# A change to a kernel

A Trainium2 kernel in raw Bass. Each change is traced through the code before it is run; then its result is given, and at the end why.

## The inputs

From the reference program:

~~~python
kernel_name = 'mk_seq_postln_d2_jaxref_r8_6ba805'
~~~

The reference program's inputs, by name, type and shape:

~~~text
L0_attn_inputs: float32 [16, 256, 128]
L0_attn_ln1_g: float32 [128]
L0_attn_ln1_b: float32 [128]
L0_attn_ln2_g: float32 [128]
L0_attn_ln2_b: float32 [128]
L0_attn_tm_mix_k: float32 [128]
L0_attn_tm_mix_v: float32 [128]
L0_attn_tm_mix_r: float32 [128]
L0_attn_tm_Wk: float32 [128, 128]
L0_attn_tm_Wv: float32 [128, 128]
L0_attn_tm_Wr: float32 [128, 128]
L0_attn_time_decay: float32 [128]
L0_attn_time_first: float32 [128]
L0_attn_Wo: float32 [128, 128]
L0_attn_cm_mix_k: float32 [128]
L0_attn_cm_mix_r: float32 [128]
L0_attn_cm_Wk: float32 [128, 512]
L0_attn_cm_Wv: float32 [512, 128]
L0_attn_cm_Wr: float32 [128, 128]
L0_ffn_router_w: float32 [128, 8]
L0_ffn_router_b: float32 [8]
L0_ffn_w1: float32 [8, 128, 1024]
L0_ffn_b1: float32 [8, 1024]
L0_ffn_w2: float32 [8, 512, 128]
L0_ffn_b2: float32 [8, 128]
L1_attn_W_qkv: float32 [128, 384]
L1_attn_qn_w: float32 [128]
L1_attn_kn_w: float32 [128]
L1_attn_W_out: float32 [128, 128]
L1_attn_b_out: float32 [128]
L1_ffn_gamma_x: float32 [128]
L1_ffn_gamma_slot: float32 [128]
L1_ffn_slot_embeds: float32 [8, 64, 128]
L1_ffn_w1: float32 [128, 512]
L1_ffn_w2: float32 [512, 128]
~~~

## The kernel

This version passes the check below. Parts that the changes do not touch are left out, as marked.

~~~python
from contextlib import ExitStack
import concourse.bass as bass
from concourse import mybir
ALU = mybir.AluOpType
ACT = mybir.ActivationFunctionType
F32 = mybir.dt.float32
BF16 = mybir.dt.bfloat16
I32 = mybir.dt.int32
AX = mybir.AxisListType.X
P = 128
U = 2
C_IDENT, C_UPPER, C_BLOCK, C_HEADS = 0, 128, 256, 384
# ... lines 13 to 15 left out
class Chain:
    def __init__(self, eng, sem, turn=0, per_turn=0):
        self.eng, self.sem, self.turn, self.per_turn, self.n = eng, sem, turn, per_turn, 0
    def step(self, ins):
        ins.then_inc(self.sem, 1)
        self.n += 1
        return self.n
    def wait(self, n=None):
        n = self.n if n is None else n
        self.eng.wait_ge(self.sem, self.turn * self.per_turn + n if self.per_turn else n)
# ... lines 26 to 30 left out
def two_layer_kernel(nc, x_in, vecs_in, rows_in, consts_in, w, out):
    SEQ, T, D = x_in.shape
# ... lines 33 to 37 left out
    E, _, GLU = w["w1"].shape
    XH = GLU // 2
    XC = XH // P
# ... lines 41 to 54 left out
    with ctx:
# ... lines 56 to 85 left out
        GC = GLU // P
# ... lines 87 to 127 left out
        NEG_W, U_PLUS_W, MINUS_U_W = decay[:, 0:1], decay[:, 1:2], decay[:, 2:3]
# ... lines 129 to 140 left out
        def bufs(name, shape, dt=F32, scope=rw):
            return [sb(f"{name}{u}", shape, dt, scope) for u in range(U)]
# ... lines 143 to 152 left out
        normed2 = bufs("normed2", [P, NT, D])
        normed3 = bufs("normed3", [P, NT, D])
        h1_cols = bufs("h1_cols", [P, T + 1])
# ... lines 156 to 172 stand in the diff
        x01 = bufs("x01", [P, NT, D])
        k_relu = bufs("k_relu", [P, HC, T])
        k_sq = bufs("k_sq", [P, HC, T])
        rc_tanh = bufs("rc_tanh", [P, NT, D])
        gated = bufs("gated", [P, NT, D])
# ... lines 178 to 184 stand in the diff
        logits = sb("logits", [P, TURN_TILES, E], scope=rw)
        best = sb("best", [P, TURN_TILES], scope=rw)
        candidate = sb("candidate", [P, TURN_TILES, E], scope=rw)
# ... lines 188 to 225 left out
        pool_slots = sem("pool_slots", rwkv_sems)
        borders_set = sem("borders_set", rwkv_sems)
        vec_n = sem("vec_n", rwkv_sems)
# ... lines 229 to 234 stand in the diff
            return ap.rearrange("p (j d) -> p j d", d=D)
        FULL = "NMCR"
        def follows(turn):
# ... lines 238 to 250 left out
        def bufs(name, shape, dt=F32, scope=ex):
            return [sb(f"{name}{u}", shape, dt, scope) for u in range(U)]
# ... lines 253 to 293 left out
            def step(parts, s, h):
                for u in range(U):
                    if "S" in parts and u < pairs_of(parts, "S"):
                        sp.wait_ge(y_rows_ready[u], s + 2)
                        sp.dma_start(sorted_y[bass.ds((s * U + u) * P, P), :], y_rows[u][:, :]
                                     ).then_inc(y_stored[u], 16)
                    if "W" in parts and not (isinstance(s, int) and (s + 3) * U + u >= USED_TILES):
                        settle(sp, lin_ready[u], s + 2, sp_passed)
                        load_w1(s + 3, (h + 1) % 2, u)
# ... lines 303 to 322 left out
            def step(parts, i, h):
                s = i * 2 + h
                for u in range(U):
                    if "S" in parts and u < pairs_of(parts, "S"):
                        e2 = expert_of(s, u)
                        pe.wait_ge(hidden_ready[u], s + 1)
                        pe.wait_ge(y_rows_ready[u], s + 1)
                        dst = bank(u, 3, 0, D)
                        for c in range(XC):
                            last = pe.matmul(dst, hidden[u][:, c, :], w2[:, bass.ds(e2, 1), c, :].squeeze(1),
                                             start=(c == 0), stop=(c == XC - 1))
                        last.then_inc(down_ready[u], 1)
                    if "F" in parts and u < pairs_of(parts, "F"):
                        parity = (h + 1) % 2
                        pe.wait_ge(w1_loaded[parity][u], (i + (h + 1) // 2) * 16 + 16)
                        pe.wait_ge(xg_cols_ready[u], s + 2)
                        for k, first, done in ((2, XC, gate_in_ready), (1, 0, lin_ready)):
                            for c in range(XC):
                                lo = (first + c) * P
                                last = pe.matmul(bank(u, k, c * P, (c + 1) * P),
                                                 w1[parity][u][:, lo:lo + P], xg_cols[u][:, :],
                                                 start=True, stop=True)
                            last.then_inc(done[u], 1)
                    if u == 0 and "T" in parts:
                        for v in range(U):
                            pe.wait_ge(xg_loaded[h][v], i * 16 + 32)
                            if "F" in parts:
                                pe.wait_ge(xg_cols_ready[v], s + 2)
                            pe.transpose(bank(v, 0, 0, P), xg[h][v][:, :], ident).then_inc(xg_turned[v], 1)
# ... lines 352 to 358 left out
        def experts_scalar(act):
            def step(parts, i, h):
                s = i * 2 + h
                for u in range(U):
                    if "F" in parts and u < pairs_of(parts, "F"):
                        e1 = act.value_load(tile_expert[0:1, bass.ds((s + 1) * U + u, 1)], min_val=0, max_val=E - 1)
                        act.wait_ge(gate_in_ready[u], s + 2)
                        for c in range(XC):
                            act.activation(gate[u][:, c, :], bank(u, 2, c * P, (c + 1) * P), ACT.Sigmoid,
                                           bias=b1_cols[:, bass.ds(e1 * GC + XC + c, 1)]
                                           ).then_inc(gate_ready[u], 1)
                    if "T" in parts:
                        act.wait_ge(xg_turned[u], s + 3)
                        if "F" in parts:
                            act.wait_ge(lin_ready[u], s + 2)
                        act.activation(xg_cols[u][:, :], bank(u, 0, 0, P), ACT.Copy).then_inc(xg_cols_ready[u], 1)
# ... lines 375 to 380 left out
        def experts_vector(dve):
            def step(parts, i, h):
                s = i * 2 + h
                for u in range(U):
                    if "S" in parts and u < pairs_of(parts, "S"):
                        e2 = dve.value_load(tile_expert[0:1, bass.ds(s * U + u, 1)], min_val=0, max_val=E - 1)
                        dve.wait_ge(down_ready[u], s + 1)
                        dve.wait_ge(y_stored[u], s * 16 + 16)
                        dve.tensor_tensor(y_rows[u][:, :], bank(u, 3, 0, D),
                                          b2_rows[:, bass.ds(e2, 1), :].squeeze(1), ALU.add
                                          ).then_inc(y_rows_ready[u], 1)
                    if "F" in parts and u < pairs_of(parts, "F"):
                        e1 = dve.value_load(tile_expert[0:1, bass.ds((s + 1) * U + u, 1)], min_val=0, max_val=E - 1)
                        dve.wait_ge(lin_ready[u], s + 2)
                        for c in range(XC):
                            dve.wait_ge(gate_ready[u], (s + 1) * XC + c + 1)
                            last = dve.scalar_tensor_tensor(hidden[u][:, c, :], bank(u, 1, c * P, (c + 1) * P),
                                                            b1_cols[:, bass.ds(e1 * GC + c, 1)], gate[u][:, c, :],
                                                            ALU.add, ALU.mult)
                        last.then_inc(hidden_ready[u], 1)
# ... lines 401 to 407 left out
            c.wait(c.step(dve.tensor_tensor(of_expert[:, :, :], first_of[:, :].unsqueeze(2).to_broadcast(wide),
                                            preference.unsqueeze(1).to_broadcast(wide), ALU.is_equal)))
            c.wait(c.step(dve.tensor_tensor(of_expert[:, :, :], of_expert[:, :, :],
                                            moved[:, :].unsqueeze(1).to_broadcast(wide), ALU.mult)))
            c.wait(c.step(dve.tensor_reduce(moved_by[:, :], of_expert[:, :, :], AX, ALU.add)))
            dve.tensor_tensor(slot_of[:, :], place_f[:, :], moved_by[:, :], ALU.add)
# ... lines 414 to 420 left out
            def step(s, h):
                for u in range(U):
                    row = row_of(s + 4, u)
                    settle(pool, xg_turned[u], s + 3, pool_passed)
                    fetch(row, h, u)
# ... lines 426 to 442 left out
        with nc.Block() as block:
            @block.sync
            def _(sp):
# ... lines 446 to 456 left out
                def step(parts, n, m, c, r):
                    if "N" in parts:
                        for u in range(U):
                            if parts != "N":
                                sp.wait_ge(R["normed1_ready"][u], n * NT + NT)
                            sp.dma_start(x_in_rows[u][:, :, :], x_rows[bass.ds(n * U + u, 1)].squeeze(0)
                                         ).then_inc(R["x_in_loaded"][u], 16)
                    if parts == "N":
                        weights()
                    if "M" in parts:
                        for u in range(U):
                            sp.wait_ge(R["x01_ready"][u], m + 1)
                            sp.dma_start(x_res[u][:, :, :], x_rows[bass.ds(m * U + u, 1)].squeeze(0)
                                         ).then_inc(R["x_res_loaded"][u], 16)
                    if "R" in parts:
                        for u in range(U):
                            sp.wait_ge(R["normed3_ready"][u], r * NT + NT)
                            sp.dma_start(xa[:, bass.ds((r * U + u) * NT, NT), :], normed3[u][:, :, :]
                                         ).then_inc(R["xa_saved"][u], 16)
                        if follows(r) and parts != "R":
                            sp.wait_ge(scattered, r * 16 * TURN_TILES)
                        for u in range(U if parts != "R" else 0):
                            sp.dma_start(stage[u][:, :, :], normed3[u][:, :, :]).then_inc(stage_ready[u], 16)
                    if parts == "NM":
                        sp.wait_ge(zero_made, 1)
                        sp.dma_start(sorted_x[E * REGION:SORTED_ROWS, :].rearrange("(t p) d -> p t d", p=P),
                                     zeros[:, :].unsqueeze(1).to_broadcast([P, SPARE, D])).then_inc(zeroed_sem, 16)
                    if parts == "NMC":
                        sp.dma_start(b1_rows[:, :], w["b1"].rearrange("e (c f) -> (e c) f", f=P)).then_inc(rows_in_sem, 16)
                        sp.dma_start(rows[:, :, :], rows_in.partition_broadcast(P)).then_inc(rows_in_sem, 16)
                        sp.dma_start(b2_rows[:, :, :], w["b2"].partition_broadcast(P)).then_inc(rows_in_sem, 16)
                        sp.dma_start(w2[:, :, :, :], w["w2"].rearrange("e (c p) d -> p e c d", p=P)
                                     ).then_inc(expert_w_sem, 16)
                        sp.dma_start(w_qkv[:, :], w["W_qkv"]).then_inc(layer1_w_sem, 16)
                        sp.dma_start(w_out[:, :], w["W_out"]).then_inc(layer1_w_sem, 16)
                        sp.dma_start(ffn_w1[:, :], w["ffn_w1"]).then_inc(layer1_w_sem, 16)
                        sp.dma_start(ffn_w2[:, :, :], w["ffn_w2"].rearrange("(c p) d -> p c d", p=P)).then_inc(layer1_w_sem, 16)
                        sp.dma_start(slot_rows[:, :, :], w["slots"].rearrange("(c p) d -> p c d", p=P)).then_inc(layer1_w_sem, 16)
                        sp.dma_start(gx_col[:, :], rows_in[R_GX:R_GX + 1, :].rearrange("o d -> d o")).then_inc(gx_sem, 16)
# ... lines 496 to 499 left out
            def _(pe):
# ... lines 501 to 508 left out
                def step(parts, n, m, c, r):
                    def keys_and_values(u):
                        pe.wait_ge(R["h1_ready"][u], m + 1)
                        mixed_columns(bank(u, 1, 0, T), h1_cols[u], "tm_Wk", 0, D)
                        mixed_columns(bank(u, 1, T, 2 * T), h1_cols[u], "tm_Wv", 0, D
                                      ).then_inc(R["kv_ready"][u], 1)
                    def time_receptance(u):
                        pe.wait_ge(R["h1_ready"][u], m + 1)
# ... lines 517 to 520 left out
                        mixed_columns(bank(u, 3, 0, T), h1_cols[u], "tm_Wr", 0, D).then_inc(R["r_ready"][u], 1)
                    def turn_second(u):
                        pe.wait_ge(R["normed2_ready"][u], c * NT + NT)
                        pe.wait_ge(R["x01_ready"][u], c + 2)
                        turn(bank(u, 0), normed2[u], R["turned2"][u])
# ... lines 526 to 528 left out
                    def turn_first(u):
                        pe.wait_ge(R["normed1_ready"][u], n * NT + 2 * NT)
                        if "M" in parts:
                            pe.wait_ge(R["take_ready"][u], m + 1)
                        turn(bank(u, 1), normed1[u], R["turned1"][u])
                    def first_keys(u):
                        pe.wait_ge(R["h2_ready"][u], c + 1)
                        if "M" in parts:
                            pe.wait_ge(R["r_done"][u], m + 1)
# ... lines 538 to 559 left out
                    def time_mixing_out(u):
                        pe.wait_ge(R["y_ready"][u], m + 1)
# ... lines 562 to 577 left out
                    def ranks():
# ... lines 579 to 584 left out
                        for t in range(TURN_TILES):
                            rest = TURN_TILES - t
                            last = pe.matmul(dst(t + 1).rearrange("p (t e) -> p t e", e=E), ones_bf[:, :],
                                             chosen[:, t:t + 1, :].to_broadcast([P, rest, E]),
# ... lines 589 to 597 left out
                    if "M" in parts:
# ... lines 599 to 602 left out
                    if "M" in parts:
# ... lines 604 to 608 left out
                    if "M" in parts:
# ... lines 610 to 627 left out
                    if "M" in parts:
# ... lines 629 to 635 left out
                    if "M" in parts:
# ... lines 637 to 639 left out
                    if "M" in parts and "R" in parts:
# ... lines 641 to 648 left out
            def _(act):
                act.wait_ge(vecs_in_sem, 16)
                act.activation(exp_decay[:, :], vec(V_DECAY), ACT.Exp).then_inc(decay_exp, 1)
                def normalise(k, t, u, src, dst):
# ... lines 653 to 656 left out
                        act.wait_ge(stage_ready[u], t * 16 + 16)
                    for j in range(NT):
                        act.activation(dst[u][:, j, :], src[u][:, j, :], ACT.Identity,
# ... lines 660 to 685 stand in the diff
                                       bias=vec(V_B2), scale=vec(V_G2)).then_inc(R["h2_ready"][u], 1)
                    def first_columns(u):
                        act.wait_ge(R["turned1"][u], n + 1)
                        act.activation(h1_cols[u][:, 1:T + 1], bank(u, 1, 0, T), ACT.Identity,
                                       bias=vec(V_B1), scale=vec(V_G1)).then_inc(R["h1_ready"][u], 1)
# ... lines 691 to 694 left out
                    def time_gate(u):
                        act.wait_ge(R["r_ready"][u], m + 1)
                        act.activation(r_tanh[u][:, :], bank(u, 3, 0, T), ACT.Tanh, scale=0.5
                                       ).then_inc(R["r_done"][u], 1)
                    def channel_gate(u):
                        act.wait_ge(R["rc_ready"][u], c + 1)
                        act.activation(rc_tanh[u][:, :, :], by_rows(bank(u, 3, 0, T)), ACT.Tanh, scale=0.5
                                       ).then_inc(R["rc_done"][u], 1)
                    def relus(u, half):
                        act.wait_ge(R["kc_ready"][u], c * HC + 2 * half + 2)
                        act.activation(k_relu[u][:, 2 * half:2 * half + 2, :],
                                       bank(u, 3 - half).rearrange("p (k t) -> p k t", t=T), ACT.Relu
# ... lines 707 to 718 left out
                    if "M" in parts:
# ... lines 720 to 722 left out
                    if "M" in parts:
# ... lines 724 to 727 left out
                    if "M" in parts:
# ... lines 729 to 732 left out
                    if "M" in parts:
# ... lines 734 to 736 left out
                    if "M" in parts:
# ... lines 738 to 758 left out
                    if "M" in parts:
# ... lines 760 to 762 left out
                    if "M" in parts:
# ... lines 764 to 770 left out
            def _(pool):
# ... lines 772 to 776 left out
                pool.memset(zeros[:, :], 0.0).then_inc(zero_made, 1)
                pool.wait_ge(ones_made, 5)
                for u in range(U):
                    pool.memset(h1_cols[u][:, 0:1], 0.0).then_inc(borders_set, 1)
# ... lines 781 to 786 stand in the diff
                    pool.memset(region[:, e:e + 1], float(e * REGION)).then_inc(borders_set, 1)
                def to_rstd(p, k, e, t, u):
                    mean_var, rstd, shift = norms[k]
                    pool.wait_ge(R[f"var{k}"][u], t * NT + NT)
                    norm_scales(p, mean_var[u], rstd[u][:, :], shift[u][:, :], e, NT, R[f"rstd{k}"][u])
                def norm_scales(p, mean_var, rstd, shift, e, wide, done):
                    p.step(pool.tensor_tensor(rstd, mean_var[:, :, 1], eps[:, e, 0:wide], ALU.add))
                    p.step(pool.tensor_scalar(shift, mean_var[:, :, 0], -1.0, None, ALU.mult))
                    p.wait()
                    p.step(pool.tensor_tensor(rstd, rstd, neg_half[:, 0:wide], ALU.pow))
                    p.wait()
                    pool.tensor_tensor(shift, shift, rstd, ALU.mult).then_inc(done, 1)
                def step(parts, n, m, c, r):
                    p1 = Chain(pool, pool_rwkv[1], n, 3)
                    p2 = Chain(pool, pool_rwkv[2], m, POOL_VALUES + 3 * U)
                    p3 = Chain(pool, pool_rwkv[3], c, 3 * U)
                    def find_places(r):
# ... lines 804 to 811 left out
                        while half:
                            q.wait()
                            q.step(pool.tensor_tensor(own_place[:, :, 0:half], own_place[:, :, 0:half],
                                                      own_place[:, :, half:2 * half], ALU.add))
                            half //= 2
                        q.wait()
# ... lines 818 to 835 left out
                    def cross(u):
                        pool.wait_ge(vec_m, m * VALUE_STEPS + BOTH_STEP[u])
                        p2.step(pool.tensor_tensor(in_halves(crossed[u][:, :]), in_halves(frac[u][:, 0, :]),
                                                   in_halves(frac[u][:, 1, :])[:, ::-1, :], ALU.mult))
                    if parts == "CR":
# ... lines 841 to 844 left out
                        q.wait()
# ... lines 846 to 856 left out
                    if "M" in parts:
# ... lines 858 to 860 left out
                    if "M" in parts:
# ... lines 862 to 864 left out
                    if "M" in parts:
# ... lines 866 to 871 left out
                    if "R" in parts and "M" not in parts:
# ... lines 873 to 877 left out
            def _(dve):
                def mix_weights(names, done):
                    for n in names:
                        now, before = mixed[n]
                        c = prep.step(dve.tensor_scalar(now[:, :], before[:, :], vec(mix_of[n]), None, ALU.mult))
                        prep.wait(c)
# ... lines 884 to 886 left out
                dve.wait_ge(decay_exp, 1)
                prep.step(dve.tensor_scalar(NEG_W, exp_decay[:, :], -1.0, None, ALU.mult))
                prep.wait()
# ... lines 890 to 896 stand in the diff
                    dve.sem_inc(R["xa_saved"][u], 16)
                    dve.sem_inc(stage_ready[u], 16)
                def stats(q, k, src, u):
# ... lines 900 to 906 left out
                def highest(q, m, u):
                    dve.wait_ge(R["kv_ready"][u], m + 1)
                    return q.step(dve.tensor_tensor_scan(peak[u][:, 1:T + 1], NEG_W.to_broadcast([P, T]),
                                                         bank(u, 1, 0, T), -1e38, ALU.add, ALU.max))
                def exponents(q, u, highest_run):
# ... lines 912 to 939 stand in the diff
                                                    frac[u][:, 1, T // 2:T], ALU.mult))
                def inverse(q, u, product_run):
                    q.wait(product_run)
                    return q.step(dve.reciprocal(recip[u][:, :], product[u][:, :]))
                def receive(q, m, u):
                    dve.wait_ge(R["r_done"][u], m + 1)
                    dve.wait_ge(pool_rwkv[2], m * (POOL_VALUES + 3 * U) + u + 1)
                    return q.step(dve.scalar_tensor_tensor(crossed[u][:, :], r_tanh[u][:, :], 1.0,
                                                           crossed[u][:, :], ALU.add, ALU.mult))
                def mixed_values(q, u, received):
                    q.wait(received)
                    dve.tensor_tensor(in_halves(y_cols[u][:, :]), in_halves(crossed[u][:, :]),
                                      recip[u][:, :].unsqueeze(1).to_broadcast([P, 2, T // 2]), ALU.mult
                                      ).then_inc(R["y_ready"][u], 1)
                wide = [P, TURN_TILES, E]
                def save_logits(q, r):
                    for u in range(U):
                        dve.wait_ge(R["logits_ready"][u], r + 1)
                        q.step(dve.tensor_tensor(logits[:, u * NT:(u + 1) * NT, :],
                                                 bank(u, 0, T, T + NT * E).rearrange("p (j e) -> p j e", e=E),
                                                 router_b[:, :].unsqueeze(1).to_broadcast([P, NT, E]), ALU.add))
                def best_logit(q):
                    q.wait(2)
                    q.step(dve.tensor_reduce(best[:, :], logits[:, :, :], AX, ALU.max))
                def candidates(q):
                    q.wait(3)
                    q.step(dve.tensor_tensor(candidate[:, :, :], logits[:, :, :],
                                             best[:, :].unsqueeze(2).to_broadcast(wide), ALU.is_ge))
                def preferences(q):
                    q.wait(4)
                    q.step(dve.tensor_tensor(candidate[:, :, :], candidate[:, :, :],
                                             preference.unsqueeze(1).to_broadcast(wide), ALU.mult))
                def first_candidate(q, r):
                    q.wait(5)
                    q.step(dve.tensor_reduce(first_of[:, bass.ds(r * TURN_TILES, TURN_TILES)], candidate[:, :, :], AX, ALU.max))
                def choice(q, r):
                    q.wait(6)
                    if follows(r):
                        dve.wait_ge(pool_place, (r - 1) * PLACE_STEPS + 1)
                    dve.tensor_tensor(chosen[:, 0:TURN_TILES, :],
                                      first_of[:, bass.ds(r * TURN_TILES, TURN_TILES)].unsqueeze(2).to_broadcast(wide),
                                      preference.unsqueeze(1).to_broadcast(wide), ALU.is_equal
                                      ).then_inc(chosen_ready, 1)
                def places(r):
                    full = [P, TURN_TILES + 1, E]
                    dve.wait_ge(ranks_ready, r + 1)
                    dve.tensor_tensor(place[:, :, :],
                                      bank(1, 3, T, T + (TURN_TILES + 1) * E).rearrange("p (t e) -> p t e", e=E),
                                      place[:, TURN_TILES:TURN_TILES + 1, :].to_broadcast(full), ALU.add
                                      ).then_inc(places_ready, 1)
                def own_places(q):
                    dve.wait_ge(places_ready, TURNS)
                    dve.wait_ge(pool_place, (TURNS - 1) * PLACE_STEPS)
                    q.wait(q.step(dve.tensor_tensor(own_place[:, :, :], place[:, 0:TURN_TILES, :],
                                                    chosen[:, 0:TURN_TILES, :], ALU.mult)))
                    q.wait(q.step(dve.tensor_reduce(last_place[:, :], own_place[:, :, :], AX, ALU.add)))
                    dve.tensor_copy(last_slots[:, :], last_place[:, :]).then_inc(slots_ready, 1)
                    dve.tensor_copy(place_f[:, TILES - TURN_TILES:TILES], last_place[:, :])
                def first_sum(q, m, u):
                    dve.wait_ge(R["wo_ready"][u], m + 1)
                    dve.wait_ge(R["x_res_loaded"][u], m * 16 + 16)
                    dve.tensor_tensor(x1[u][:, :, :], x_res[u][:, :, :], by_rows(bank(u, 0, 0, T)),
                                      ALU.add).then_inc(R["x1_ready"][u], 1)
                def sum_with_input(u):
                    dve.scalar_tensor_tensor(x01[u][:, :, :], x_res[u][:, :, :], 2.0, by_rows(bank(u, 0, 0, T)),
                                             ALU.mult, ALU.add).then_inc(R["x01_ready"][u], 1)
# ... lines 1006 to 1008 left out
                def gate_values(q, c, u):
                    dve.wait_ge(R["rc_done"][u], c + 1)
                    dve.wait_ge(R["cv_ready"][u], c + 1)
                    return q.step(dve.scalar_tensor_tensor(gated[u][:, :, :], rc_tanh[u][:, :, :], 1.0,
                                                           by_rows(bank(u, 2, 0, T)), ALU.add, ALU.mult))
                def second_sum(q, c, u, gate):
                    dve.wait_ge(R["x01_ready"][u], c + 2)
                    q.wait(gate)
                    return q.step(dve.scalar_tensor_tensor(gated[u][:, :, :], gated[u][:, :, :], 0.5,
                                                           x01[u][:, :, :], ALU.mult, ALU.add))
                def second_stats(q, u, added):
                    q.wait(added)
                    return stats(q, 3, gated, u)
                def step(parts, n, m, c, r):
                    qn = Chain(dve, vec_n, n, U * NT)
                    qm = Chain(dve, vec_m, m, VALUE_STEPS)
                    qc = Chain(dve, vec_c, c, 8)
                    qr = Chain(dve, vec_r, r, 6) if "R" in parts else None
# ... lines 1027 to 1032 stand in the diff
                    if "M" in parts:
                        highest1 = highest(qm, m, 1)
                    if "N" in parts:
                        spread(qn, 1, 0, taken0)
                        dve.wait_ge(R["x_in_loaded"][1], n * 16 + 16)
# ... lines 1038 to 1043 stand in the diff
                    if parts == "N":
                        dve.wait_ge(tm_w_sem, 48)
                        mix_weights(("tm_Wk", "tm_Wv", "tm_Wr"), tm_mixed)
# ... lines 1047 to 1049 left out
                        prep.wait()
                        dve.wait_ge(router_b_sem, 16)
                        dve.wait_ge(consts_in_sem, 16)
                        dve.tensor_copy(ident_bf[:, :], ident)
                        dve.tensor_copy(upper_bf[:, :], consts[:, C_UPPER:C_UPPER + P])
# ... lines 1055 to 1062 stand in the diff
                        received0 = receive(qm, m, 0)
# ... lines 1064 to 1075 stand in the diff
                        inverse(qm, 1, multiplied1)
                        received1 = receive(qm, m, 1)
                    if "C" in parts:
# ... lines 1079 to 1087 left out
                    if "M" in parts:
                        first_sum(qm, m, 0)
# ... lines 1090 to 1100 left out
                    if "M" in parts:
                        summed0 = first_stats(qm, m, 0)
                        mixed_values(qm, 1, received1)
                        if "R" in parts:
                            first_candidate(qr, r)
                        spread(qm, 2, 0, summed0)
# ... lines 1107 to 1110 left out
                    if "M" in parts:
                        first_sum(qm, m, 1)
                        summed1 = first_stats(qm, m, 1)
                    if "R" in parts:
                        places(r)
                    if "M" in parts:
                        spread(qm, 2, 1, summed1)
                        qm.close()
# ... lines 1119 to 1124 left out
                    if "M" in parts:
# ... lines 1126 to 1128 left out
                    if "M" in parts:
# ... lines 1130 to 1135 left out
                def then(ins):
                    c.wait(c.step(ins))
# ... lines 1138 to 1141 left out
                then(dve.tensor_tensor(more_than[:, :, :], counted[:, :].unsqueeze(2).to_broadcast([P, E, TILES]),
                                       full_tiles.unsqueeze(1).to_broadcast([P, E, TILES]), ALU.is_gt))
                then(dve.tensor_reduce(tiles_of[:, :], more_than[:, :, :], AX, ALU.add))
                c.step(dve.tensor_scalar(skipped[:, :], tiles_of[:, :], -float(P), float(REGION), ALU.mult, ALU.add))
                then(dve.tensor_tensor_scan(tiles_end[:, :], restart[:, 1:1 + E], tiles_of[:, :],
                                            0.0, ALU.mult, ALU.add))
                then(dve.tensor_tensor(ended[:, :, :], tiles_end[:, :].unsqueeze(1).to_broadcast([P, XTILES, E]),
                                       tile_number.unsqueeze(2).to_broadcast([P, XTILES, E]), ALU.is_le))
                then(dve.tensor_reduce(expert_f[:, :], ended[:, :, :], AX, ALU.add))
                dve.tensor_scalar(tile_expert[:, :], expert_f[:, :], float(E - 1), None, ALU.min
                                  ).then_inc(tables_ready, 1)
                then(dve.tensor_tensor(ended[:, :, :], ended[:, :, :],
                                       skipped[:, :].unsqueeze(1).to_broadcast([P, XTILES, E]), ALU.mult))
                then(dve.tensor_reduce(row_f[:, :], ended[:, :, :], AX, ALU.add))
                dve.scalar_tensor_tensor(tile_rows[:, :], tile_number, float(P), row_f[:, :], ALU.mult, ALU.add
# ... lines 1157 to 1165 left out
        def bufs(name, shape, dt=F32, scope=l1):
            return [sb(f"{name}{u}", shape, dt, scope) for u in range(U)]
# ... lines 1168 to 1221 left out
        names = """idx_ready y_gathered var_a rstd_a var_b rstd_b var_e rstd_e qk_squared kept mix_added xb_ready
# ... lines 1223 to 1254 left out
        with nc.Block() as block:
            @block.sync
            def _(sp):
                def step(at, parts):
                    if "C" in parts:
                        u, n = at(-2)
                        sp.wait_ge(S["final_ready"][u], n * NT + NT)
                        sp.dma_start(out_rows[bass.ds(n * 2 + u, 1)].squeeze(0), final[u][:, :, :]
                                     ).then_inc(S["final_stored"][u], 16)
# ... lines 1264 to 1424 left out
            def _(act):
                act.wait_ge(layer1_w_sem, 16 * 5)
                def step(at, parts):
# ... lines 1428 to 1436 left out
                    if f:
                        act.wait_ge(S["xn_turned"][uf], nf * 2 + uf + 1)
                        act.activation(xn_cols[uf][:, :], banks[:, 4, 0:T], ACT.Identity, scale=gx_col[:, 0:1]
# ... lines 1440 to 1446 left out
                    if b:
                        act.wait_ge(S["slots_turned"][ub], nb + 1)
                        act.activation(slots_cols[ub][:, :], banks[:, 6, :], ACT.Identity, scale=gx_col[:, 0:1]
                                       ).then_inc(S["slots_cols_ready"][ub], 1)
                        gelus((0, 1, 2))
                    if a:
                        act.wait_ge(S["q_turned"][ua], na * 2 + ua + 1)
                        act.activation(q_cols[ua][:, :], banks[:, 0, 0:T], ACT.Relu, scale=vec(V_QN)
# ... lines 1455 to 1460 left out
                    if f:
                        act.wait_ge(S["by_token_shifted"][uf], nf + 1)
                        for j in range(NT):
                            act.activation(dispatch[uf][:, j, :], banks[:, 4 + j, :], ACT.Exp
# ... lines 1465 to 1476 left out
            def _(pool):
# ... lines 1478 to 1487 left out
                def step(at, parts):
                    a = "A" in parts
                    ua, na = at(1)
                    def to_rstd(u, var_sem, value, mv, dst, done, c):
                        pool.wait_ge(var_sem, value)
                        c.step(pool.tensor_tensor(dst[u][:, :], mv[u][:, :, 1], eps[:, EPS_LN, 0:NT], ALU.add))
                        c.wait()
# ... lines 1495 to 1503 left out
                    if a:
# ... lines 1505 to 1508 left out
                        c.wait()
# ... lines 1510 to 1515 left out
                    if "F" in parts:
# ... lines 1517 to 1519 left out
                        pool.tensor_tensor(x_kept[u][:, :, :], xc[u][:, :, :], zeros[:, :].unsqueeze(1).to_broadcast([P, NT, D]),
                                           ALU.add).then_inc(S["kept"][u], 1)
                    if "E" in parts and a:
                        normal_e()
                    if a:
# ... lines 1525 to 1532 left out
                        c.wait()
# ... lines 1534 to 1540 left out
            def _(dve):
# ... lines 1542 to 1559 left out
                def step(at, parts):
# ... lines 1561 to 1572 left out
                    if a:
                        dve.wait_ge(S["qk_squared"][ua], na + 1)
                        dve.tensor_reduce(qk_sq[ua][:, :].rearrange("p (m j) -> p j m", j=NT),
                                          qk_squares[ua][:, :, :].rearrange("p j (m d) -> p j m d", d=D),
                                          AX, ALU.add).then_inc(S["qk_sq_ready"][ua], 1)
# ... lines 1578 to 1585 left out
                    if a:
# ... lines 1587 to 1595 left out
                        ca.wait()
# ... lines 1597 to 1615 left out
                    if a:
# ... lines 1617 to 1619 left out
                        ca.wait()
                        ca.step(dve.reciprocal(norm_inv[ua][:, :, :], norm_inv[ua][:, :, :]))
                        ca.wait()
# ... lines 1623 to 1626 left out
                    if e:
# ... lines 1628 to 1630 left out
                        ce.wait()
# ... lines 1632 to 1640 left out
                    if a:
# ... lines 1642 to 1645 left out
                        ca.wait()
# ... lines 1647 to 1663 left out
                    if f:
# ... lines 1665 to 1668 left out
                        cf.wait()
# ... lines 1670 to 1673 left out
                    if b:
                        o = banks[:, 7, 0:NT * N129].rearrange("p (j n) -> p j n", n=N129)
                        dve.wait_ge(S["mix_ready"][ub], nb + 1)
                        dve.wait_ge(S["kept"][ub], nb + 1)
                        cb.step(dve.reciprocal(out_inv[ub][:, :], o[:, :, D]))
                        cb.wait()
# ... lines 1680 to 1683 left out
                        cb.wait()
# ... lines 1685 to 1735 left out
~~~

## The check

Each version is built for the chip and then run in the instruction-level simulator with its race detector on. The run must end, and the outputs must be finite and agree with the reference within bounds. A version can fail by a data race, a semaphore race, a deadlock, NaN or inf, wrong values, a read of memory that it has not written, or a refusal by the build. The simulator fills memory that was never written with NaN and refuses most reads of bytes that still belong to an earlier tile.

## Change 1, to the kernel above

~~~diff
--- before.py
+++ after.py
@@ -156,17 +156,19 @@
         h2_cols = bufs("h2_cols", [P, T + 1])
         peak = bufs("peak", [P, T + 1])
         delta = bufs("delta", [P, T])
-        TAKE_OUT, TAKE_STATE, KEEP_STATE, KEEP_OUT = range(4)
-        below_peak = bufs("below_peak", [P, 4, T])
-        take = bufs("take", [P, 2, 2, T])
-        keep_state = bufs("keep_state", [P, 2, T])
-        keep_out = bufs("keep_out", [P, T])
-        state = bufs("state", [P, 2 * T + 1])
+        OUT, STATE = range(2)
+        MOST = 32.0
+        capped = bufs("capped", [P, T])
+        take_below = bufs("take_below", [P, T])
+        keep_below = bufs("keep_below", [P, T])
+        take = bufs("take", [P, 2, 2 * T + 2])
+        keep_state = bufs("keep_state", [P, 2, T + 1])
+        state = bufs("state", [P, 2 * T + 2])
         frac = bufs("frac", [P, 2, T])
         recip = bufs("recip", [P, T // 2])
         product = bufs("product", [P, T // 2])
         crossed = bufs("crossed", [P, T])
-        BOTH_STEP, VALUE_STEPS, POOL_VALUES = (5, 11), 18, U
+        BOTH_STEP, VALUE_STEPS, POOL_VALUES = (4, 9), 16, U
         r_tanh = bufs("r_tanh", [P, T])
         y_cols = bufs("y_cols", [P, T])
         x1 = bufs("x1", [P, NT, D])
@@ -178,7 +180,7 @@
         xa_cols = bufs("xa_cols", [P, T])
         R = {n: pair(n, rwkv_sems) for n in """x_in_loaded x_res_loaded
             var1 var2 var3 rstd1 rstd2 rstd3 normed1_ready normed2_ready normed3_ready
-            turned1 turned2 h1_ready h2_ready kv_ready r_ready r_done delta_ready args_ready exps_ready y_ready
+            turned1 turned2 h1_ready h2_ready kv_ready r_ready r_done delta_ready capped_ready args_ready exps_ready y_ready
             wo_ready x1_ready x01_ready kc_ready relu_ready sq_ready rc_ready rc_done cv_ready
             turned3 xa_cols_ready logits_ready take_ready xa_saved""".split()}
         TURN_TILES = U * NT
@@ -229,6 +231,10 @@
         vec_m = sem("vec_m", rwkv_sems)
         vec_c = sem("vec_c", rwkv_sems)
         pool_rwkv = {k: sem(f"pool_rwkv{k}", rwkv_sems) for k in (1, 2, 3)}
+        def values_of(u):
+            return take[u][:, :, 0:T]
+        def weights_of(u):
+            return take[u][:, :, T + 1:2 * T + 1]
         def in_halves(ap):
             return ap.rearrange("p (h t) -> p h t", h=2)
         def by_rows(ap):
@@ -660,26 +666,22 @@
                                        bias=shift[u][:, j:j + 1], scale=rstd[u][:, j:j + 1]
                                        ).then_inc(R[f"normed{k}_ready"][u], 1)
                 def step(parts, n, m, c, r):
-                    def below(u, which, sign, offset):
-                        act.activation(below_peak[u][:, which, :], delta[u][:, :], ACT.Relu,
-                                       bias=offset, scale=sign).then_inc(R["args_ready"][u], 1)
                     def shares_taken(u):
                         act.wait_ge(R["delta_ready"][u], m + 1)
-                        below(u, TAKE_OUT, -1.0, 0.0)
-                        below(u, TAKE_STATE, -1.0, U_PLUS_W)
-                        act.wait_ge(R["args_ready"][u], m * 4 + 2)
-                        act.activation(take[u][:, :, 1, :], below_peak[u][:, 0:2, :], ACT.Exp, scale=-1.0
+                        act.activation(take_below[u][:, :], delta[u][:, :], ACT.Relu, bias=U_PLUS_W, scale=-1.0
+                                       ).then_inc(R["args_ready"][u], 1)
+                        act.wait_ge(R["capped_ready"][u], m + 1)
+                        act.activation(weights_of(u)[:, OUT, :], capped[u][:, :], ACT.Exp)
+                        act.wait_ge(R["args_ready"][u], m * 2 + 1)
+                        act.activation(weights_of(u)[:, STATE, :], take_below[u][:, :], ACT.Exp, scale=-1.0
                                        ).then_inc(R["exps_ready"][u], 1)
                     def shares_kept(u):
-                        below(u, KEEP_STATE, 1.0, MINUS_U_W)
-                        below(u, KEEP_OUT, 1.0, 0.0)
-                        act.wait_ge(R["args_ready"][u], m * 4 + 3)
-                        act.activation(keep_state[u][:, :, :],
-                                       below_peak[u][:, KEEP_STATE:KEEP_STATE + 1, :].to_broadcast([P, 2, T]),
+                        act.activation(keep_below[u][:, :], delta[u][:, :], ACT.Relu, bias=MINUS_U_W
+                                       ).then_inc(R["args_ready"][u], 1)
+                        act.wait_ge(R["args_ready"][u], m * 2 + 2)
+                        act.activation(keep_state[u][:, :, 0:T],
+                                       keep_below[u][:, :].unsqueeze(1).to_broadcast([P, 2, T]),
                                        ACT.Exp, scale=-1.0).then_inc(R["exps_ready"][u], 1)
-                        act.wait_ge(R["args_ready"][u], m * 4 + 4)
-                        act.activation(keep_out[u][:, :], below_peak[u][:, KEEP_OUT, :], ACT.Exp, scale=-1.0
-                                       ).then_inc(R["exps_ready"][u], 1)
                     def second_columns(u):
                         act.wait_ge(R["turned2"][u], c + 1)
                         act.activation(h2_cols[u][:, 1:T + 1], bank(u, 0, 0, T), ACT.Identity,
@@ -781,6 +783,8 @@
                     pool.memset(h2_cols[u][:, 0:1], 0.0).then_inc(borders_set, 1)
                     pool.memset(peak[u][:, 0:1], -1e38).then_inc(borders_set, 1)
                     pool.memset(state[u][:, 0:1], 0.0).then_inc(borders_set, 1)
+                    pool.memset(take[u][:, STATE, T:T + 1], 0.0).then_inc(borders_set, 1)
+                    pool.memset(keep_state[u][:, 0, T:T + 1], 0.0).then_inc(borders_set, 1)
                 pool.memset(chosen[:, TURN_TILES, :], 0.0).then_inc(borders_set, 1)
                 for e in range(E):
                     pool.memset(place[:, TURN_TILES, e:e + 1], float(e * REGION)).then_inc(borders_set, 1)
@@ -890,7 +894,7 @@
                 prep.step(dve.tensor_tensor(U_PLUS_W, NEG_W, vec(V_FIRST), ALU.add))
                 prep.wait()
                 prep.step(dve.tensor_scalar(MINUS_U_W, U_PLUS_W, -1.0, None, ALU.mult))
-                dve.wait_ge(borders_set, 4 * U + 1 + 2 * E)
+                dve.wait_ge(borders_set, 6 * U + 1 + 2 * E)
                 for u in range(U):
                     dve.sem_inc(R["normed1_ready"][u], NT)
                     dve.sem_inc(R["x01_ready"][u], 1)
@@ -912,28 +916,28 @@
                     q.wait(highest_run)
                     dve.scalar_tensor_tensor(delta[u][:, :], bank(u, 1, 0, T), vec(V_FIRST), peak[u][:, 0:T],
                                              ALU.add, ALU.subtract).then_inc(R["delta_ready"][u], 1)
+                def limited(m, u):
+                    dve.wait_ge(R["delta_ready"][u], m + 1)
+                    dve.tensor_scalar(capped[u][:, :], delta[u][:, :], MOST, None, ALU.min
+                                      ).then_inc(R["capped_ready"][u], 1)
                 def take_values(m, u):
                     v = bank(u, 1, T, 2 * T)
-                    dve.wait_ge(R["exps_ready"][u], m * 3 + 1)
-                    dve.tensor_tensor(take[u][:, :, 0, :], take[u][:, :, 1, :],
-                                      v.unsqueeze(1).to_broadcast([P, 2, T]), ALU.mult
+                    dve.wait_ge(R["exps_ready"][u], m * 2 + 1)
+                    dve.tensor_tensor(values_of(u), weights_of(u), v.unsqueeze(1).to_broadcast([P, 2, T]), ALU.mult
                                       ).then_inc(R["take_ready"][u], 1)
                 def run_state(q, m, u):
                     dve.wait_ge(R["take_ready"][u], m + 1)
-                    dve.wait_ge(R["exps_ready"][u], m * 3 + 2)
-                    return q.step(dve.tensor_tensor_scan(state[u][:, 1:2 * T + 1],
-                                                         keep_state[u][:, :, :].rearrange("p s t -> p (s t)"),
-                                                         take[u][:, 1, :, :].rearrange("p s t -> p (s t)"),
+                    dve.wait_ge(R["exps_ready"][u], m * 2 + 2)
+                    return q.step(dve.tensor_tensor_scan(state[u][:, 1:2 * T + 2],
+                                                         keep_state[u][:, :, :].rearrange("p s t -> p (s t)")[:, 0:2 * T + 1],
+                                                         take[u][:, STATE, 0:2 * T + 1],
                                                          0.0, ALU.mult, ALU.add))
-                def kept_part(q, m, u, state_run):
-                    dve.wait_ge(R["exps_ready"][u], m * 3 + 3)
+                def both_parts(q, u, state_run):
                     q.wait(state_run)
                     return q.step(dve.tensor_tensor(frac[u][:, :, :],
-                                                    state[u][:, 0:2 * T].rearrange("p (s t) -> p s t", t=T),
-                                                    keep_out[u][:, :].unsqueeze(1).to_broadcast([P, 2, T]), ALU.mult))
-                def both_parts(q, u, kept):
-                    q.wait(kept)
-                    return q.step(dve.tensor_tensor(frac[u][:, :, :], frac[u][:, :, :], take[u][:, 0, :, :], ALU.add))
+                                                    take[u][:, OUT, :].rearrange("p (s t) -> p s t", s=2)[:, :, 0:T],
+                                                    state[u][:, :].rearrange("p (s t) -> p s t", s=2)[:, :, 0:T],
+                                                    ALU.add))
                 def multiplied(q, u, both):
                     q.wait(both)
                     return q.step(dve.tensor_tensor(product[u][:, :], frac[u][:, 1, 0:T // 2],
@@ -1027,6 +1031,7 @@
                     if "M" in parts:
                         highest0 = highest(qm, m, 0)
                         exponents(qm, 0, highest0)
+                        limited(m, 0)
                     if "N" in parts:
                         dve.wait_ge(R["x_in_loaded"][0], n * 16 + 16)
                         taken0 = stats(qn, 1, x_in_rows, 0)
@@ -1038,6 +1043,7 @@
                         taken1 = stats(qn, 1, x_in_rows, 1)
                     if "M" in parts:
                         exponents(qm, 1, highest1)
+                        limited(m, 1)
                     if "N" in parts:
                         spread(qn, 1, 1, taken1)
                         qn.close()
@@ -1055,8 +1061,7 @@
                     if "M" in parts:
                         take_values(m, 0)
                         state0 = run_state(qm, m, 0)
-                        kept0 = kept_part(qm, m, 0, state0)
-                        both0 = both_parts(qm, 0, kept0)
+                        both0 = both_parts(qm, 0, state0)
                         multiplied0 = multiplied(qm, 0, both0)
                         take_values(m, 1)
                         inverse(qm, 0, multiplied0)
@@ -1064,12 +1069,10 @@
                         state1 = run_state(qm, m, 1)
                     if "R" in parts:
                         save_logits(qr, r)
-                    if "M" in parts:
-                        kept1 = kept_part(qm, m, 1, state1)
                     if "R" in parts:
                         best_logit(qr)
                     if "M" in parts:
-                        both1 = both_parts(qm, 1, kept1)
+                        both1 = both_parts(qm, 1, state1)
                         assert (both0, both1) == BOTH_STEP
                         multiplied1 = multiplied(qm, 1, both1)
                         mixed_values(qm, 0, received0)
~~~

### Trace

1. The diff, hunk by hunk.
 - Buffers: `below_peak` and `keep_out` go. `capped`, `take_below` and `keep_below`, each [P, T], arrive. `take` becomes [P, 2, 2T+2], `keep_state` [P, 2, T+1], `state` [P, 2T+2]. The constants become `(4, 9), 16`.
 - Semaphores: the pair `capped_ready` is added.
 - Helpers `values_of` (0:T) and `weights_of` (T+1:2T+1).
 - ScalarE: `shares_taken` and `shares_kept` now make two `args_ready` and two `exps_ready` increments per turn, not four and three.
 - Pool: two more memsets per u. The DVE wait becomes `6 * U + 1 + 2 * E`.
 - DVE functions: `limited` is added, `kept_part` is removed, the scan has 2T+1 elements, and `both_parts` adds `take` and `state`.
 - DVE step: `limited` is called twice and the `kept` calls are dropped.

2. Layout, with T = 256 for numbers. A row of `take` has values 0..255, gap 256, weights 257..512, gap 513. `keep_state` flattened has 0..255, gap 256, 257..512, last 513. The scan reads `[:, 0:2 * T + 1]` of both, so indices 0..512, and writes `state[u][:, 1:2 * T + 2]`, 513 elements 1..513. The counts are equal. Index i of keep meets index i of take in all three ranges.

3. Are all scanned bytes written? Gap 256 of `take` STATE is set by `pool.memset(take[u][:, STATE, T:T + 1], 0.0)`, and gap 256 of keep by `pool.memset(keep_state[u][:, 0, T:T + 1], 0.0)`. Keep 513, take STATE 513 and take OUT 256 and 513 are never written. The scan stops at 512, and `both_parts` slices `[:, :, 0:T]` after a split into rows of 257, reading OUT 0..255 and 257..512. The unwritten gaps stay unread. `state[0]` comes from its old memset, and the scan writes the rest.

4. Values of the scan. state[1+i] = keep[i]*previous + take[i]. At i = 0, delta is about 1e38, since `peak[0]` is -1e38. `keep_below` is then about 1e38 and its exponential is 0. At i = 255 the last numerator lands in state[256]. At i = 256 the result is 0*finite + 0 = 0 in state[257]. The denominator then runs to state[513]. `both_parts` reads state 0..255 and 257..512, so both halves begin with 0 and hold the state before each token. That matches the shifted use of `peak[u][:, 0:T]`.

5. Arithmetic. The old form scaled state by exp(-relu(delta)) and the input by exp(-relu(-delta)). Multiplying numerator and denominator by exp(relu(delta)) gives state + exp(delta)*v over state + exp(delta), which is the new form without the cap. For the state, `U_PLUS_W` is u-w; take is exp(-relu(u-w-delta)) and keep is exp(-relu(delta-u+w)), same as before, with activation scale 1 by omission.
 Does the cap of 32 matter? Above 32 the state weighs about e^-32 against the input, below fp32 resolution unless the stored sum is enormous. At the first token state is 0 and the ratio is v*e^32/e^32 = v.

6. Overflow or underflow? Denominators reach about e^32 = 7.9e13 plus a state of at most a few hundred. `product` reaches about 6e27 and its reciprocal about 1.6e-28, a normal number. `crossed` is a numerator times a denominator, also near 1e28 times v. The maximum recurrence makes one of keep and take 1 at each step, so the state denominator stays near 1 or more after the first token, and a very negative delta does not give a zero divisor. No inf arises.

7. DVE step numbers. highest0 = 1, highest1 = 2, state0 = 3, both0 = 4, multiplied0 = 5, inverse0 = 6, received0 = 7, state1 = 8, both1 = 9. This equals `(4, 9)`, so the assert holds. Two `kept` steps leave the turn, 18 to 16. Pool's `cross` waits `m * VALUE_STEPS + BOTH_STEP[u]`, so it releases on the completed sum: at m = 0, 4 and 9; at m = 1, 20 and 25. The first stands right after `both_parts`, as `frac` needs.

8. ScalarE counts. Per turn `args_ready` gets one from `take_below` and one from `keep_below`; waits are m*2+1 and m*2+2. `exps_ready` gets one from the STATE exponential and one from `keep_state`; DVE waits m*2+1 and m*2+2. At m = 0: 1, 2. At m = 3: 7, 8. Every increment is on the one engine in order, so no other increment can meet the wait early.

9. The OUT exponential has no increment. Can DVE read `weights_of` OUT too early? `take_values` waits for the later STATE exponential. The Trainium skill's PSUM page calls the ScalarE queue strict FIFO, and its tensor-engine page repeats it; neither spells out write completion of an earlier ACTIVATE. The printed DVE code of `hidden` relies on one increment on the last of several instructions, but that is DVE. This is a small residual doubt. The STATE instruction follows in the same queue with the same [P, T] shape, and a FIFO datapath finishes the OUT one before it.

10. `capped`. `limited` waits `delta_ready >= m + 1` on its own engine, covering the same-engine read after write that the Vector page warns about. ACT waits `capped_ready >= m + 1` before reading. Reuse: DVE writes `capped` in turn m+1 after having waited for `exps_ready` m*2+1, posted behind the OUT read. Is `delta` safe? `keep_below` reads it, and the m*2+2 wait in `run_state` comes after that read.

11. Reuse of `take` and `keep_state`. ACT writes them in turn m+1 after `delta_ready` m+2, an increment on a DVE instruction queued behind the earlier scan and `both_parts`, and `both_parts` completion was waited on by `multiplied`. `take_below` and `keep_below` are ACT only, and their next writer comes after the same `delta_ready` m+2 wait, whose increment DVE posts after its waits for `exps_ready` m*2+1 and m*2+2, posted by the previous readers. `frac`: `receive` waits on pool's `cross` before the next turn writes it.

12. Pool memsets against ACT. Memset bytes are index T only; ACT writes 0:T and T+1:2T+1, and DVE values 0:T, so the bytes are disjoint. DVE waits 6U+1+2E: six memsets per u, one for `chosen`, and two per e, of which one is in an unprinted line but was already in the old 4U+1+2E.

13. Deadlock? ACT now also waits for `capped_ready`, which DVE posts directly after `delta_ready`, with a wait only on its own delta. No edge back to ACT lies between them. PE's `take_ready` wait has the same producer position, and `v` in bank 1 is still last read there.

14. Operands. All new tensor inputs are SBUF from partition 0, with `v` the only PSUM input of `take_values`. `limited` is SBUF only. Space falls from 13T+1 to 11T+8 floats per u. Two semaphores are added; their total cannot be formed from printed lines.

15. Weighing. No fault was found. The riskiest new access is DVE's read of the OUT weights, closed by the `exps_ready` increment on the following ACTIVATE in a FIFO engine. Next is the gap column, closed by the memsets and the raised `borders_set` wait. The forecast is that the run ends with matching values.

Verdict before the run: it passes the check (chance of passing: 88 in 100).

### Result

The version passed the check.

## Why change 1 passed

A near version produced NaN or inf:

~~~text
NonfiniteError: dt.float32@delta0_set:[[256, 128], [1, 256]]_acted has 128 nonfinite elements, 0.390625%
~~~

From that version to this one (the hunks that bear on the fault; 4 others are left out):

~~~diff
--- before.py
+++ after.py
@@ -158,5 +158,6 @@
         delta = bufs("delta", [P, T])
         OUT, STATE = range(2)
-        MOST = 2.0 ** 43
+        MOST = 32.0
+        capped = bufs("capped", [P, T])
         take_below = bufs("take_below", [P, T])
         keep_below = bufs("keep_below", [P, T])
@@ -180,5 +181,5 @@
         R = {n: pair(n, rwkv_sems) for n in """x_in_loaded x_res_loaded
             var1 var2 var3 rstd1 rstd2 rstd3 normed1_ready normed2_ready normed3_ready
-            turned1 turned2 h1_ready h2_ready kv_ready r_ready r_done delta_ready args_ready exps_ready y_ready
+            turned1 turned2 h1_ready h2_ready kv_ready r_ready r_done delta_ready capped_ready args_ready exps_ready y_ready
             wo_ready x1_ready x01_ready kc_ready relu_ready sq_ready rc_ready rc_done cv_ready
             turned3 xa_cols_ready logits_ready take_ready xa_saved""".split()}
@@ -670,5 +671,6 @@
                         act.activation(take_below[u][:, :], delta[u][:, :], ACT.Relu, bias=U_PLUS_W, scale=-1.0
                                        ).then_inc(R["args_ready"][u], 1)
-                        act.activation(weights_of(u)[:, OUT, :], delta[u][:, :], ACT.Exp)
+                        act.wait_ge(R["capped_ready"][u], m + 1)
+                        act.activation(weights_of(u)[:, OUT, :], capped[u][:, :], ACT.Exp)
                         act.wait_ge(R["args_ready"][u], m * 2 + 1)
                         act.activation(weights_of(u)[:, STATE, :], take_below[u][:, :], ACT.Exp, scale=-1.0
@@ -915,10 +917,13 @@
                     dve.scalar_tensor_tensor(delta[u][:, :], bank(u, 1, 0, T), vec(V_FIRST), peak[u][:, 0:T],
                                              ALU.add, ALU.subtract).then_inc(R["delta_ready"][u], 1)
+                def limited(m, u):
+                    dve.wait_ge(R["delta_ready"][u], m + 1)
+                    dve.tensor_scalar(capped[u][:, :], delta[u][:, :], MOST, None, ALU.min
+                                      ).then_inc(R["capped_ready"][u], 1)
                 def take_values(m, u):
                     v = bank(u, 1, T, 2 * T)
                     dve.wait_ge(R["exps_ready"][u], m * 2 + 1)
-                    dve.scalar_tensor_tensor(values_of(u), weights_of(u), MOST,
-                                             v.unsqueeze(1).to_broadcast([P, 2, T]), ALU.min, ALU.mult
-                                             ).then_inc(R["take_ready"][u], 1)
+                    dve.tensor_tensor(values_of(u), weights_of(u), v.unsqueeze(1).to_broadcast([P, 2, T]), ALU.mult
+                                      ).then_inc(R["take_ready"][u], 1)
                 def run_state(q, m, u):
                     dve.wait_ge(R["take_ready"][u], m + 1)
@@ -1027,4 +1032,5 @@
                         highest0 = highest(qm, m, 0)
                         exponents(qm, 0, highest0)
+                        limited(m, 0)
                     if "N" in parts:
                         dve.wait_ge(R["x_in_loaded"][0], n * 16 + 16)
@@ -1038,4 +1044,5 @@
                     if "M" in parts:
                         exponents(qm, 1, highest1)
+                        limited(m, 1)
                     if "N" in parts:
                         spread(qn, 1, 1, taken1)
~~~

The weak place is the first token. `peak` starts at -1e38, so `delta`, formed by subtracting `peak[u][:, 0:T]`, is about 1e38 in column 0 of every partition. `exp` of that overflows fp32. The line that prevents it is `dve.tensor_scalar(capped[u][:, :], delta[u][:, :], MOST, None, ALU.min`, with `MOST = 32.0`. ScalarE waits for `capped_ready` and computes `Exp` of `capped`, at most about 7.9e13.

The near version ran `act.activation(weights_of(u)[:, OUT, :], delta[u][:, :], ACT.Exp)` and in the printed lines applied `MOST = 2.0 ** 43` with `ALU.min` only in the later DVE instruction of `take_values`. That cap would have kept the infinity out of its products, but the infinity had already been produced. The message names `delta0` with suffix `_acted` and 128 nonfinite elements. A [128, 256] tile has 32768 elements and 128/32768 is 0.390625%, which fits one column in each of 128 partitions. That it is column 0 is inferred from the `peak` memset.

The deciding rule comes from the check and the message: an activation that produces NaN or inf fails, even if a later minimum removes it. With the cap at 32, `product` reaches at most about 6e27, within fp32. Beyond the cap the state's share is below fp32 resolution, and at the first token the state is 0, so the ratio is still v.

The trace in hindsight. The forecast was right. Steps 4 to 6 carry it: `delta` near 1e38, the ratio under the cap, then the bound e^32 and the product near 6e27. They never say that uncapped `Exp` overflows, and step 15 ranks the OUT weights read and the gap column as riskiest instead of the cap.

Step 12 is false in "one is in an unprinted line": both memsets per `e`, for `place` and `region`, are printed with `then_inc(borders_set, 1)`, so 6U + 1 + 2E is fully countable.

The pass settles, for the simulator, step 9's doubt about the OUT `Exp` that carries no increment. The chip is not run.

To carry over. When a change drops a guard that kept an exponent's argument at or below zero, evaluate the argument at the sentinel start value and check that the cap comes before the `Exp`, since this check fails an infinity that a later minimum would remove.
